# A change to a kernel

A Trainium2 kernel in Tile. Each change is traced through the code before it is run; then its result is given, and at the end why.

## The inputs

From the reference program:

~~~python
kernel_name = 'mk_flamingo_gated_d4_seqx_r4_766c80'
~~~

The reference program's inputs, by name, type and shape:

~~~text
x: float32 [4, 512, 512]
ctx_1024: float32 [4, 512, 256]
fside_BxSx2_0: float32 [4, 512, 2]
g_xattn: float32 [4]
g_ffn: float32 [4]
L0_xattn_Wq: float32 [512, 512]
L0_xattn_bq: float32 [512]
L0_xattn_Wk: float32 [256, 512]
L0_xattn_bk: float32 [512]
L0_xattn_Wv: float32 [256, 512]
L0_xattn_bv: float32 [512]
L0_xattn_Wkv_dca: float32 [256, 1024]
L0_xattn_bkv_dca: float32 [1024]
L0_xattn_qn_w: float32 [32]
L0_xattn_qn_b: float32 [32]
L0_xattn_kn_w: float32 [32]
L0_xattn_kn_b: float32 [32]
L0_xattn_kn_dca_w: float32 [32]
L0_xattn_kn_dca_b: float32 [32]
L0_xattn_Wo: float32 [512, 512]
L0_xattn_bo: float32 [512]
L0_ffn_up_weight: float32 [2048, 512]
L0_ffn_down_weight: float32 [512, 2048]
L0_ffn_up_scale: float32 [2048]
L0_ffn_down_scale: float32 [512]
L0_ffn_output_scale: float32 [1]
L1_xattn_Wq: float32 [128, 256]
L1_xattn_bq: float32 [128]
L1_xattn_Wk: float32 [128, 256]
L1_xattn_bk: float32 [128]
L1_ffn_weight: int8 [512, 512]
L1_ffn_w_scale: float32 [512, 1]
L1_ffn_bias: float32 [512]
L2_xattn_in_proj_w: float32 [512, 256]
L2_xattn_conv_w: float32 [512, 4]
L2_xattn_conv_b: float32 [512]
L2_xattn_x_proj_w: float32 [48, 512]
L2_xattn_dt_proj_w: float32 [512, 16]
L2_xattn_dt_proj_b: float32 [512]
L2_xattn_A_log: float32 [512, 16]
L2_xattn_D: float32 [512]
L2_ffn_gate_w: float32 [8, 512]
L2_ffn_w_gate: float32 [8, 512, 352]
L2_ffn_w_up: float32 [8, 512, 352]
L2_ffn_w_down: float32 [8, 352, 512]
L3_xattn_Wq: float32 [512, 512]
L3_xattn_Wkv: float32 [256, 1024]
L3_xattn_Wout: float32 [512, 512]
L3_xattn_bout: float32 [512]
L3_ffn_Wsh_up: float32 [2, 512, 256]
L3_ffn_Wsh_down: float32 [2, 256, 512]
L3_ffn_Wrt_up: float32 [16, 512, 256]
L3_ffn_Wrt_down: float32 [16, 256, 512]
L3_ffn_W_router: float32 [512, 16]
~~~

## The kernel

This version passes the check below. Parts that the changes do not touch are left out, as marked.

~~~python
import math
from contextlib import ExitStack, contextmanager
import concourse.bass as bass
import concourse.tile as tile
from concourse import mybir
from concourse.masks import make_identity
from concourse._compat import with_exitstack
F32 = mybir.dt.float32
BF16 = mybir.dt.bfloat16
F16 = mybir.dt.float16
I8 = mybir.dt.int8
I32 = mybir.dt.int32
# ... lines 13 to 16 left out
P = 128
NB = 4
S = 512
D = 512
DC = D // P
TB = S // P
NT = NB * TB
# ... lines 24 to 30 left out
            self.end()
        self.waiting.append((f, args))
    def end(self):
        for f, args in self.waiting:
            f(*args)
        self.waiting = []
class Net:
# ... lines 38 to 44 stand in the diff
            tc.tile_pool(name="rows", bufs=1, space=bass.MemoryType.DRAM)
        )
        self.gx = self.const.tile([P, 4], F32, name="gx")
        self.gf = self.const.tile([P, 4], F32, name="gf")
        nc.sync.dma_start(self.gx, a["g_xattn"].partition_broadcast(P))
        nc.sync.dma_start(self.gf, a["g_ffn"].partition_broadcast(P))
        self.x = []
        for b in range(NB):
            for t in range(b * TB, (b + 1) * TB):
                xt = self.const.tile([P, D], F32, name=f"x_{t}")
# ... lines 55 to 60 left out
        nc.gpsimd.affine_select(
            out=self.tri, in_=self.tri, pattern=[[1, P]], compare_op=ALU.is_gt, fill=0.0,
# ... lines 63 to 66 left out
        self.sorted = {}
        for name, blocks in (("s5", NT * 2 + 8), ("s7", NT * 2 + 16)):
            rows = [self.dp.tile([blocks * P, D], F32, name=f"{name}_{k}") for k in ("xs", "ys")]
            self.sorted[name] = (blocks, *rows)
# ... lines 71 to 78 left out
        nc.scalar.activation(self.gf, self.gf, AF.Tanh)
    @contextmanager
    def pools(self, **bufs):
        with ExitStack() as stack:
            for name, n in bufs.items():
                space = {"space": bass.MemoryType.PSUM} if name[0:2] == "ps" else {}
                p = self.tc.tile_pool(name=name, bufs=n, reuse_waits="tile", **space)
                setattr(self, name, stack.enter_context(p))
# ... lines 87 to 104 stand in the diff
        self.nc.sync.dma_start(
            t, self.a["ctxT"][:, b * S : (b + 1) * S].rearrange("(c p) n -> p c n", p=P)
        )
        return t
    def w(self, name):
        return self.wp.tile([P, 2048], F32, tag="w", name=name)
    def u(self, name):
        return self.up.tile([P, 2048], F32, tag="u", name=name)
    def t(self, name):
        return self.tp.tile([P, 512], F32, tag="t", name=name)
# ... lines 115 to 129 left out
    def lnstats(self, name, tiles, key=""):
# ... lines 131 to 134 left out
        for i, x in enumerate(tiles):
# ... lines 136 to 139 left out
        nc.scalar.activation(rs, mv[:, :, 1], AF.Sqrt, bias=self.eps[1e-5])
        nc.vector.reciprocal(rs, rs)
        return mv, rs
    def ln(self, name, tiles, out=None):
# ... lines 144 to 146 left out
        for i, x in enumerate(tiles):
            xl = out[:, i, :] if out is not None else self.t(f"xl_{name}_{i}")
# ... lines 149 to 153 left out
    def lnT(self, name, b, out=None, room=None):
        nc = self.nc
        xl = self.ln(name, self.x[b * TB : (b + 1) * TB], out=out)
        xT = (room or self.u)(f"xT_{name}").rearrange("p (c n) -> p c n", c=DC)
        for c in range(DC):
# ... lines 159 to 162 left out
                )
            self.evict(c, xT[:, c, :], pt)
        return xT
    def transposed(self, name, src, dst, i=0):
        pt = self.mm(f"ptr_{name}")
        for c in range(4):
            self.nc.tensor.transpose(
# ... lines 170 to 204 stand in the diff
        LEAD = 12
        cxs = {0: self.context("s0", 0)}
        wkv = self.w("s0_wkv").rearrange("p (c n) -> p c n", c=CC)
        wq = self.w("s0_wq").rearrange("p (c n) -> p c n", c=DC)
        wd = self.u("s0_wd").rearrange("p (c n) -> p c n", c=CC)
        wo = self.w("s0_wo").rearrange("p (c n) -> p c n", c=DC)
        nc.sync.dma_start(wkv, a["s0_wkv"].rearrange("(c p) n -> p c n", p=P))
# ... lines 212 to 218 left out
        bo = self.bcast("s0_bo", a["s0_bo"])
        fixed = lambda name, shape, dtype=F32: self.gp.tile(shape, dtype, tag=name, name=name)
        bvs = fixed("s0_bvs", [P, 2, 4])
        for i, k in enumerate(("s0_bkv", "s0_bd")):
# ... lines 223 to 226 left out
        for i, k in enumerate(("qn_w", "qn_b", "kn_w", "kn_b", "kn_dca_w", "kn_dca_b")):
            nc.sync.dma_start(nw32[:, i : i + 1], a[k].rearrange("(p o) -> p o", o=1))
        rep = fixed("s0_rep", [HD, 4, HD])
        nc.vector.tensor_copy(
            rep, self.ident[0:HD, 0:HD].unsqueeze(1).to_broadcast([HD, 4, HD])
# ... lines 232 to 244 left out
        def centre(name, v):
# ... lines 246 to 251 left out
            nc.vector.tensor_tensor(v, v, st.unsqueeze(len(shape) - 1).to_broadcast(shape), op=ALU.add)
# ... lines 253 to 261 left out
        def normed(name, v, va, rows=P):
            nc.scalar.activation(va, va, AF.Sqrt, scale=1.0 / HD, bias=self.eps[1e-6][0:rows])
            nc.vector.reciprocal(va, va)
            nc.vector.tensor_tensor(
                v, v, va.unsqueeze(2).to_broadcast([rows, va.shape[1], HD]), op=ALU.mult
            )
        stats, made = {}, {}
        def pieces(b):
# ... lines 270 to 272 left out
            xs = self.x[b * TB : (b + 1) * TB]
            kT, qT = (self.kq.tile([P, 4, S], F32, tag=k, name=f"s0_{k}_{b}") for k in ("kT", "qT"))
            v4 = self.vp.tile([P, TB, D], F32, tag="v", name=f"s0_v_{b}")
# ... lines 276 to 281 left out
            def kv(k):
# ... lines 283 to 285 left out
                for i in range(2):
                    self.chain(
# ... lines 288 to 299 left out
            def turned(k, y, dst, wi):
# ... lines 301 to 305 left out
                for i in range(2):
                    lo = (2 * y + i) * P
                    nc.scalar.activation(
                        dst[:, :, lo : lo + P], pt[:, i], AF.Identity,
                        scale=nw[:, wi : wi + 1], bias=nw[:, wi + 1 : wi + 2],
                    )
            def xT(y):
                if y == 0:
                    mv, rs = stats[b]
                    room["xl"] = []
                    for i, x in enumerate(xs):
# ... lines 317 to 321 left out
                    room["xT"] = self.u(f"s0_xT_{b}").rearrange("p (c n) -> p c n", c=DC)
# ... lines 323 to 331 left out
            def query(y):
# ... lines 333 to 335 left out
                for i in range(2):
                    t = 2 * y + i
                    self.chain(
                        pq[:, i, :],
                        [(room["xT"][:, c, t * P : (t + 1) * P], wq[:, c, :]) for c in range(DC)],
                    )
                nc.vector.tensor_tensor(
                    room["q"][:, y * 1024 : (y + 1) * 1024].rearrange("p (i n) -> p i n", i=2),
                    pq,
                    bq.unsqueeze(1).to_broadcast([P, 2, 512]),
# ... lines 346 to 355 left out
            def short():
# ... lines 357 to 369 left out
                wide = lambda r: r.unsqueeze(2).to_broadcast([P, TB * H, ND])
# ... lines 371 to 395 left out
        def second():
# ... lines 397 to 406 left out
            self.chain(
# ... lines 408 to 432 left out
            for c in range(CC):
                nc.vector.tensor_copy(
                    cr[:, c], cd[:, c].unsqueeze(2).to_broadcast([P, NB, 8, ND])
# ... lines 436 to 438 left out
            for step, base, cm in ((-ND, 0, 1), (ND, ND - 1, -1)):
                nc.gpsimd.affine_select(
                    out=mask, in_=mask, pattern=[[0, 2], [step, 8], [0, HD]],
                    compare_op=ALU.is_ge, fill=0.0, base=base, channel_multiplier=cm,
                )
            vbd = fixed("s0_vbd", [P, NB, D])
            for b in range(NB):
                pv = self.sc(f"s0_pvd_{b}")[:, 0, :]
                self.chain(
                    pv,
# ... lines 449 to 453 left out
                nc.vector.tensor_tensor(vbd[:, b, :], pv, mask, op=ALU.mult)
            made["kbd"], made["vbd"] = kbd, vbd
        maxT = {}
        def maxima():
# ... lines 458 to 475 left out
            for b in range(NB):
                kT, qT = made[b][0:2]
                for g in range(4):
                    nmx = self.s(f"s0_nmx_{b}_{g}", 16, "s0_nmx")
                    for t in range(TB):
                        for y in range(2):
# ... lines 482 to 485 left out
                            parts = []
                            for i in range(2):
                                rows = slice(32 * (2 * y + i), 32 * (2 * y + i + 1))
                                parts.append((
# ... lines 490 to 494 left out
                            def after(ps=ps, nmx=nmx, at=4 * t + 2 * y):
# ... lines 496 to 500 left out
                                freed.append(i.ins)
                            yield parts, freed[-2:-1], after
# ... lines 503 to 506 left out
        def weigh(b, g, k, prs):
# ... lines 508 to 513 left out
            def part(out, lhs):
                parts = []
                for j in range(4):
                    h = slice((4 * g + j) * HD, (4 * g + j + 1) * HD)
                    parts.append((
                        out[HD * j : HD * (j + 1), :], lhs(h), prs[j // 2][0:n, j % 2, :], flags
                    ))
                self.together(parts)
# ... lines 522 to 533 left out
        def summed(b, g, r):
            pd = self.sc(f"s0_pd_{b}_{g}")[:, 0, :]
            nc.tensor.matmul(
                pd, lhsT=made["vbd"][:, b, g * P : (g + 1) * P], rhs=made[b][3][:, g // 2, :],
# ... lines 538 to 540 left out
            nc.vector.scalar_tensor_tensor(
                oTs[b, g], pd, bv[:, g : g + 1], r, op0=ALU.add, op1=ALU.add
# ... lines 543 to 546 left out
        def project(b, y):
            po = self.sc(f"s0_po_{b}_{y}")
            for i in range(2):
                ts = slice((2 * y + i) * P, (2 * y + i + 1) * P)
                self.chain(po[:, i, :], [(oTs[b, g][:, ts], wo[:, g, :]) for g in range(4)])
            for i in range(2):
                t = 2 * y + i
                r = self.t(f"s0_r_{b}_{t}")
                nc.vector.tensor_tensor(r, po[:, i, :], bo, op=ALU.add)
                self.residual(b * TB + t, r, self.gx[:, 0:1])
        def flush(what):
            last, what.waiting = what.waiting, []
            for f, args in last:
# ... lines 560 to 566 left out
        for _ in range(LEAD):
            parts, freed, after = next(beside)
            self.together(parts, freed)
            after()
        for b in range(NB):
# ... lines 572 to 575 left out
            for g in range(4):
                for k in range(TB):
                    n = min(P, M - k * P)
                    prs = [None, None]
                    for i in (1, 0):
                        pl = self.ps4.tile([P, 2, S], F32, tag="pl", name=f"pl_s0_{b}_{g}_{k}_{i}")
                        parts, less = [], []
                        for j in (2 * i, 2 * i + 1):
                            rows = slice(32 * j, 32 * (j + 1))
                            out = pl[0:n, j % 2, :]
                            parts.append((
# ... lines 587 to 593 left out
                        more, freed, after = next(beside, None) or ([], [], None)
                        self.together(parts + more, freed)
                        self.together(less)
# ... lines 597 to 599 left out
                        nc.scalar.activation(prs[i][0:n], pl[0:n], AF.Exp)
                        if after:
                            after()
                        flush((later, behind)[i])
                        if i == 1:
                            behind(weigh, b, g, k, prs, more=True)
                        slot += 1
# ... lines 607 to 612 stand in the diff
    def residual(self, t, r, gate):
# ... lines 614 to 620 stand in the diff
        for c in range(DC):
            t = self.w(f"s1_wu_{c}")
            nc.sync.dma_start(t, a["s1_upT"][c * P : (c + 1) * P, :])
            nc.scalar.activation(t, t, AF.Sign)
            wu.append(t)
        wd = []
        for c in range(4):
# ... lines 628 to 632 left out
            nc.scalar.activation(t, t, AF.Sign)
            wd.append(v)
        us = self.s("s1_us", FC)
        nc.sync.dma_start(us, a["s1_us"].rearrange("(f p) -> p f", p=P))
        ds = self.bcast("s1_ds", a["s1_ds"])
        osc = self.s("s1_os", 1)
        nc.sync.dma_start(osc, a["s1_os"].partition_broadcast(P))
# ... lines 640 to 645 stand in the diff
            if f2 == 0:
                accs[i] = [self.mm(f"s1_acc_{i}_{t}") for t in range(HT)]
# ... lines 648 to 667 stand in the diff
                if i % 2 and f2 == 0 and b + 1 < NB:
                    xTs[b + 1] = self.lnT(f"s1_{b + 1}", b + 1)
# ... lines 670 to 678 stand in the diff
                    f = 2 * f2 + j
                    nc.scalar.activation(
# ... lines 681 to 687 stand in the diff
        wqk = self.w("s2_w")[:, 0 : CC * 256].rearrange("p (c n) -> p c n", c=CC)
        nc.sync.dma_start(wqk, a["s2_w"].rearrange("(c p) n -> p c n", p=P))
        bqk = self.s("s2_b", 2)
        nc.sync.dma_start(bqk, a["s2_b"].rearrange("(k p) -> p k", p=P))
        for b in range(NB):
            qk = []
            cx = self.context("s2", b)
            for i in range(2):
                pq = self.mm(f"s2_pq_{b}_{i}")
                self.chain(
# ... lines 698 to 707 left out
            for m in range(TB):
# ... lines 709 to 716 left out
                nc.scalar.activation(at, pe, AF.Exp, bias=nmx, accum_out=sm)
# ... lines 718 to 721 left out
            aside(2)
            for t in range(TB):
                po = self.mm(f"s2_po_{b}_{t}")
                self.chain(
                    po, [(xT[:, k, t * P : (t + 1) * P], aT[:, k, :]) for k in range(TB)]
                )
                self.residual(b * TB + t, po, self.gx[:, 1:2])
    def s3(self, aside):
        nc, a = self.nc, self.a
        MAGIC = 1.5 * 2.0**23
        w8 = self.wp.tile([P, DC, 128], I32, tag="w", name="s3_w8")
        nc.sync.dma_start(w8, a["s3_wT"].rearrange("(c p) n -> p c n", p=P))
        w = self.wp.tile([P, DC, 512], BF16, tag="w", name="s3_w")
        nc.vector.tensor_copy(w, w8.bitcast(I8))
        wsc = self.bcast("s3_wsc", a["s3_wsc"])
        bias = self.bcast("s3_bias", a["s3_bias"])
        for b in range(NB):
            xl = self.ln(f"s3_{b}", self.x[b * TB : (b + 1) * TB])
            aside(1)
# ... lines 741 to 748 left out
            for t in range(TB):
# ... lines 750 to 757 left out
                for c in range(DC):
# ... lines 759 to 763 left out
                self.chain(po, [(qT[:, c * P : (c + 1) * P], w[:, c, :]) for c in range(DC)])
# ... lines 765 to 769 left out
                nc.vector.tensor_tensor(h, r, bias, op=ALU.add)
                self.residual(b * TB + t, h, self.gf[:, 1:2])
    def states(self):
        nc, a = self.nc, self.a
        N, EC = 16, DC
# ... lines 775 to 777 left out
        wx = fixed("s4_wx", [P, EC, 3 * N])
        for i in range(3):
            nc.sync.dma_start(
                wx[:, :, i * N : (i + 1) * N],
                a["s4_xT"].rearrange("(c p) n -> p c n", p=P)[:, :, 32 * i : 32 * i + N],
            )
        wdt = fixed("s4_wdt", [N, 512])
        nc.sync.dma_start(wdt, a["s4_dtT"])
        cw = fixed("s4_cw", [P, EC, 4])
        nc.sync.dma_start(cw, a["s4_cw"].rearrange("(c p) k -> p c k", p=P))
        vec = fixed("s4_vec", [P, 3, EC])
        for i, k in enumerate(("s4_cb", "s4_dtb", "s4_D")):
            nc.sync.dma_start(vec[:, i, :], a[k].rearrange("(c p) -> p c", p=P))
        am = fixed("s4_A", [P, EC, N])
# ... lines 792 to 794 left out
        names = (("dl", 512), ("du", 512), ("u", 512), ("bc", 2 * N), ("y", 512))
        rows = [
            {k: self.dp.tile([n, S], F32, name=f"s4_{k}_{b}") for k, n in names} for b in range(NB)
        ]
        self.out4 = [r["y"] for r in rows]
        pre = lambda name: self.psb.tile([P, S], F32, tag="pre", name=f"s4_{name}")
        def pieces(b):
            part = lambda k, e: rows[b][k][e * P : (e + 1) * P, :]
            room = {}
            def channels(e):
                if e == 0:
                    room["cx"] = self.context("s4", b)
                    room["u"] = self.up.tile([P, EC, S], F32, tag="u4", name=f"s4_u_{b}", bufs=1)
                pi = pre(f"pi_{b}_{e}")
# ... lines 809 to 814 stand in the diff
                nc.scalar.copy(xp[:, 3 : S + 3], pi)
                xc = self.t(f"s4_xc_{b}_{e}")
                nc.vector.tensor_scalar(xc, xp[:, 0:S], cw[:, e, 0:1], None, op0=ALU.mult)
                for k in range(1, 4):
                    nc.vector.scalar_tensor_tensor(
                        xc, xp[:, k : S + k], cw[:, e, k : k + 1], xc, op0=ALU.mult, op1=ALU.add
                    )
                u = room["u"][:, e, :]
                nc.scalar.activation(u, xc, AF.Silu, bias=vec[:, 0, e : e + 1])
# ... lines 824 to 844 stand in the diff
                    nc.vector.scalar_tensor_tensor(z, z1, -1.0, z, op0=ALU.add, op1=ALU.subtract)
                for z1 in z1s:
                    nc.scalar.activation(z1, z1, AF.Ln)
                for e, v, z, z1 in zip(es, vs, zs, z1s):
                    nc.vector.tensor_tensor(z1, z1, z, op=ALU.subtract)
                    nc.vector.tensor_tensor(v, v, z1, op=ALU.add)
                    nc.sync.dma_start(part("dl", e), v)
                    nc.vector.tensor_tensor(z1, v, room["u"][:, e, :], op=ALU.mult)
                    nc.sync.dma_start(part("du", e), z1)
# ... lines 854 to 860 stand in the diff
                self.qp.tile([P, S], F32, tag=k, name=f"s4_{k}_{b}_{e}_{n}", bufs=bufs)
                for k, bufs in (("B", 4), ("C", 5), ("da", 2), ("h", 7))
            )
            db = self.psb.tile([P, S], F32, tag="db", name=f"s4_db_{b}_{e}_{n}")
            for t, i in ((br, n), (cr, N + n)):
                nc.sync.dma_start(t, rows[b]["bc"][i, :].partition_broadcast(P))
            nc.vector.tensor_tensor(db, br, du, op=ALU.mult)
# ... lines 868 to 871 left out
        def summed(n, hs, y):
            parts = []
            for i, h in enumerate(hs):
                for r in range(2):
                    at = r if i == 0 else 1 - r
                    k = slice(64 * r, 64 * (r + 1))
                    parts.append((
# ... lines 879 to 888 stand in the diff
                got = {}
                for k in ("dl", "du", "u"):
                    got[k] = self.qp.tile(
                        [P, S], F32, tag=f"r{k}", name=f"s4_r{k}_{b}_{e}", bufs=1 + (k != "u")
                    )
                    nc.sync.dma_start(got[k], rows[b][k][e * P : (e + 1) * P, :])
                y = self.psb.tile([P, 2, S], F32, tag="y", name=f"s4_y_{b}_{e}")
                waiting = []
                for n in range(0, N, 2):
# ... lines 898 to 901 left out
                    if todo and n % 6 == 2:
                        todo.pop(0)()
                    yield
# ... lines 905 to 908 left out
                nc.vector.scalar_tensor_tensor(
                    u, u, vec[:, 2, e : e + 1], y[:, 0, :], op0=ALU.mult, op1=ALU.add
# ... lines 911 to 913 left out
    def s4(self):
        nc = self.nc
        EC = DC
        for b in range(NB):
            y = self.w(f"s4_y4_{b}").rearrange("p (c n) -> p c n", c=EC)
            nc.sync.dma_start(y, self.out4[b].rearrange("(c p) n -> p c n", p=P))
            g4 = self.w(f"s4_g_{b}")
            g = g4.rearrange("p (c n) -> p c n", c=EC)
            self.ln(f"s4_{b}", self.x[b * TB : (b + 1) * TB], out=g)
            nc.scalar.activation(g4, g4, AF.Silu)
            for e in range(EC):
                nc.vector.tensor_tensor(g[:, e, :], g[:, e, :], y[:, e, :], op=ALU.mult)
            for t in range(TB):
                pt = self.mm(f"s4_pt_{b}_{t}")
                for e in range(EC):
# ... lines 929 to 931 left out
                self.residual(b * TB + t, pt, self.gx[:, 2:3])
    def top2(self, name, xl, wr, E, keep=None):
        nc = self.nc
        pr = self.mm(f"{name}_pr")
        for b in range(NB):
            xT = self.lnT(f"{name}_{b}", b, out=xl[b])
            if keep is not None:
                keep.append(xT)
            for t in range(b * TB, (b + 1) * TB):
                self.chain(
                    pr[:, t * E : (t + 1) * E],
                    [
                        (xT[:, c, (t % TB) * P : (t % TB + 1) * P], wr[:, c, :])
                        for c in range(DC)
# ... lines 946 to 948 left out
        wide = lambda v: v.unsqueeze(2).to_broadcast([P, NT, E])
# ... lines 950 to 952 left out
        down = down.unsqueeze(1).to_broadcast([P, NT, E])
        big = lambda k: self.sp.tile([P, NT * E], F32, tag=f"top_{k}", name=f"{name}_{k}", bufs=1)
        row = lambda k: self.sp.tile([P, NT], F32, tag=f"row_{k}", name=f"{name}_{k}", bufs=1)
        p, q = three(big("p")), three(big("q"))
        m = row("m")
# ... lines 958 to 964 left out
        for i in range(2):
            top = row(f"top{i}")
# ... lines 967 to 982 left out
    def places(self, name, hots, E):
        nc = self.nc
        blocks = self.sorted[name][0]
# ... lines 986 to 988 left out
        room = self.u(f"{name}_room")
        hot, keep, cnt, upto = (room[:, 256 * k : 256 * k + NT * E] for k in range(4))
        nc.vector.tensor_tensor(t3(hot), hots[0], hots[1], op=ALU.add)
        before = self.mm(f"{name}_before")[:, 0 : NT * E]
        inside = self.mm(f"{name}_inside")[:, 0 : NT * E]
        nc.tensor.matmul(before, lhsT=self.tri, rhs=hot, start=True, stop=True)
# ... lines 995 to 1012 left out
        js = tmp("js", blocks)
        nc.gpsimd.iota(
            js, pattern=[[1, blocks]], base=0, channel_multiplier=0,
            allow_small_or_imprecise_dtypes=True,
        )
        le = room[:, 1024 : 1024 + blocks * E].rearrange("p (j e) -> p j e", e=E)
        nc.vector.tensor_tensor(
            le,
            end.unsqueeze(1).to_broadcast([P, blocks, E]),
            js.unsqueeze(2).to_broadcast([P, blocks, E]),
            op=ALU.is_le,
        )
        of = tmp("of", blocks)
        nc.vector.tensor_reduce(of, le, axis=AX.X, op=ALU.add)
        ofi = self.sp.tile([P, blocks], I32, tag="pl_ofi", name=f"{name}_ofi", bufs=1)
        nc.vector.tensor_scalar(ofi, of, float(E - 1), None, op0=ALU.min)
        nc.vector.tensor_tensor(nb, end, nb, op=ALU.subtract)
        nc.vector.tensor_scalar(nb, nb, float(P), None, op0=ALU.mult)
        nc.vector.tensor_tensor(upto, upto, cnt, op=ALU.subtract)
        nc.vector.tensor_tensor(
            u3, u3, nb.unsqueeze(2).to_broadcast([P, E, NT]), op=ALU.add
# ... lines 1034 to 1046 left out
    def scatter(self, name, rows, places):
        nc, tc = self.nc, self.tc
        xs = self.sorted[name][1]
        done = []
        for t in range(NT):
            for ati in places:
                i = nc.gpsimd.indirect_dma_start(
                    out=xs,
# ... lines 1055 to 1058 left out
                for other in done:
                    tc.declare_no_dep(i.ins, other.ins, reason="no two scatters write the same row")
                done.append(i)
    def block(self, name, j):
        if j % 4 == 0:
            self.rows = self.u(f"{name}_xb_{j}").rearrange("p (k n) -> p k n", k=4)
            self.nc.gpsimd.dma_start(
                self.rows,
                self.sorted[name][1][j * P : (j + 4) * P, :].rearrange("(k p) n -> p k n", p=P),
            )
        xT = self.t(f"{name}_xbT_{j}").rearrange("p (c n) -> p c n", c=DC)
# ... lines 1070 to 1073 left out
    def put(self, name, j, po):
# ... lines 1075 to 1077 left out
        if j % 4 == 3:
            self.nc.gpsimd.dma_start(
                self.sorted[name][2][(j - 3) * P : (j + 1) * P, :].rearrange(
# ... lines 1081 to 1084 left out
    def gather(self, name, places, weights):
        nc = self.nc
        for t in range(NT):
            for i, (ati, w) in enumerate(zip(places, weights)):
                y = self.t(f"{name}_g_{t}_{i}")
                nc.gpsimd.indirect_dma_start(
                    out=y,
                    out_offset=None,
                    in_=self.sorted[name][2],
                    in_offset=bass.IndirectOffsetOnAxis(ap=ati[:, t : t + 1].bitcast(U32), axis=0),
                )
                self.residual(t, y, w[:, t : t + 1])
    def s5(self):
        nc, a = self.nc, self.a
        E, I = 8, 352
        parts = [(0, P), (P, P), (2 * P, I - 2 * P)]
        wr = self.const.tile([P, DC, E], F32, name="s5_wr")
# ... lines 1102 to 1108 left out
        wt = self.gated("s5", hots, tops, m, self.gf[:, 2:3])
        places, ofi = self.places("s5", hots, E)
        self.scatter("s5", [xl[t // TB][:, t % TB, :] for t in range(NT)], places)
        for j in range(self.sorted["s5"][0]):
            e = self.expert(ofi, j, E)
            one = bass.ds(e, 1)
            wg = self.w(f"s5_wg_{j}")[:, 0 : DC * I].rearrange("p (c n) -> p c n", c=DC)
            nc.sync.dma_start(wg, a["s5_wg"][one].rearrange("e (c p) n -> p (e c) n", p=P))
            wu = self.w(f"s5_wu_{j}")[:, 0 : DC * I].rearrange("p (c n) -> p c n", c=DC)
            nc.sync.dma_start(wu, a["s5_wu"][one].rearrange("e (c p) n -> p (e c) n", p=P))
# ... lines 1119 to 1127 left out
            for i, ww in enumerate((wg, wu)):
                for k, (lo, n) in enumerate(parts):
                    self.chain(
                        pg[0:n, i, k * P : (k + 1) * P],
                        [(ww[:, c, lo : lo + n], xT[:, c, :]) for c in range(DC)],
                    )
            g = self.t(f"g_s5_{j}")
            last = parts[2][1]
            for rows, cols in ((P, slice(0, 2 * P)), (last, slice(2 * P, 3 * P))):
                nc.scalar.activation(g[0:rows, cols], pg[0:rows, 0, cols], AF.Silu)
                nc.vector.tensor_tensor(
                    g[0:rows, cols], g[0:rows, cols], pg[0:rows, 1, cols], op=ALU.mult
                )
            po = self.mm(f"s5_po_{j}")
            self.chain(
                po, [(g[0:n, k * P : (k + 1) * P], wd[0:n, k, :]) for k, (_, n) in enumerate(parts)]
# ... lines 1144 to 1146 left out
    def s6(self):
        nc, a = self.nc, self.a
        H, HD = 32, 16
        wq = self.w("s6_wq").rearrange("p (c n) -> p c n", c=DC)
        wkv = self.w("s6_wkv").rearrange("p (c n) -> p c n", c=CC)
        wo = self.w("s6_wo").rearrange("p (c n) -> p c n", c=DC)
# ... lines 1153 to 1155 left out
        bo = self.bcast("s6_bo", a["s6_bo"])
# ... lines 1157 to 1165 left out
        for name, shift in (("cos", 0.25), ("sin", 0.0)):
            an = self.const.tile([P, NT * 8], F32, name=f"s6_{name}")
            v = an.rearrange("p (t k f) -> p t k f", k=2, f=4)
            for k in range(2):
                nc.vector.tensor_tensor(
                    v[:, :, k, :],
                    pos[:, :, k : k + 1].to_broadcast([P, NT, 4]),
                    fr.unsqueeze(1).to_broadcast([P, NT, 4]),
# ... lines 1174 to 1187 left out
        def rope(name, ps, t, fill):
            out = self.rp.tile([P, H, 32], F32, tag="r", name=f"rope_{name}")
            nc.gpsimd.memset(out[:, :, 16:32], 0.0)
            if fill:
                nc.gpsimd.memset(out[:, :, 16:17], fill)
            x = ps.rearrange("p (m h k) -> p m h k", m=2, h=H)
            cos, sin = (v[:, t, :].unsqueeze(1).to_broadcast([P, H, 8]) for v in trig)
# ... lines 1195 to 1223 left out
        def pieces(b):
# ... lines 1225 to 1231 left out
            xs = self.x[b * TB : (b + 1) * TB]
            room = {}
            cols = lambda k: slice(k * P, (k + 1) * P)
            def key(k):
                pkv = self.sc(f"s6_pkv_{b}_{k}")
                for i in range(2):
                    half = slice(512 * i, 512 * (i + 1))
                    self.chain(
                        pkv[:, i, :], [(cx[:, c, cols(k)], wkv[:, c, half]) for c in range(CC)]
# ... lines 1241 to 1245 left out
            def keyT(k):
                headsT(
                    f"s6k_{b}_{k}", room.pop(("k", k)),
                    lambda y, pt: nc.scalar.mul(kT[y][:, :, cols(k)], pt, HD**-0.5),
                )
            def xT(y):
                if y == 0:
                    mv, rs = stats[b]
                    room["xl"] = []
                    for i, x in enumerate(xs):
# ... lines 1256 to 1260 left out
                    room["xT"] = self.up.tile([P, DC, S], F32, tag="xT", name=f"s6_xT_{b}")
                pt = self.sc(f"s6_ptx_{b}_{y}")
                for i in range(2):
                    for t in range(TB):
                        nc.tensor.transpose(
                            pt[:, i, cols(t)], room["xl"][t][:, cols(2 * y + i)], self.ident
                        )
                nc.scalar.copy(room["xT"][:, 2 * y : 2 * y + 2, :], pt)
            def query(t):
                pq = self.mm(f"s6_pq_{b}_{t}")
                self.chain(pq, [(room["xT"][:, c, cols(t)], wq[:, c, :]) for c in range(DC)])
                room["q", t] = rope(f"q_{b}_{t}", pq, b * TB + t, None)
            def queryT(t):
                headsT(
                    f"s6q_{b}_{t}", room.pop(("q", t)),
                    lambda y, pt: nc.scalar.copy(qT[y][:, :, cols(t)], pt),
# ... lines 1277 to 1288 left out
        def maxima():
# ... lines 1290 to 1301 left out
            for b in range(NB):
                kT, qT = made[b][0:2]
                for g in range(8):
                    for t in range(TB):
                        for y in range(2):
# ... lines 1307 to 1310 left out
                            parts = []
                            for i in range(2):
                                rows = slice(32 * (2 * y + i), 32 * (2 * y + i + 1))
                                parts.append((
# ... lines 1315 to 1319 left out
                            def after(ps=ps, dst=top[g % 2][:, t, 2 * y : 2 * y + 2, 16:17]):
# ... lines 1321 to 1324 left out
                                freed.append(i.ins)
                            yield parts, freed[-2:-1], after
# ... lines 1327 to 1330 left out
        def flush(what):
            last, what.waiting = what.waiting, []
            for f, args in last:
                f(*args)
        def weigh(b, g, k, prs):
# ... lines 1336 to 1338 left out
            parts = []
            for j in range(4):
                h = 4 * g + j
                parts.append((
# ... lines 1343 to 1347 left out
            self.together(parts)
# ... lines 1349 to 1352 left out
        def norm(b, g, oT):
            if g == 0:
                o4s[b] = self.up.tile([P, TB, D], F32, tag="o", name=f"s6_o_{b}")
# ... lines 1356 to 1363 left out
            nc.vector.tensor_tensor(
                o4s[b][:, :, 64 * g : 64 * (g + 1)].rearrange("p t (h d) -> p t h d", d=HD),
                v[:, :, :, 0:16],
                ri.to_broadcast([P, TB, 4, HD]),
# ... lines 1368 to 1371 left out
        def project(b, t):
            oT = self.t(f"s6_oTT_{b}_{t}").rearrange("p (c n) -> p c n", c=DC)
# ... lines 1374 to 1377 left out
        def projected(b, t, oT):
            po = self.mm(f"s6_po_{b}_{t}")
            self.chain(po, [(oT[:, c, :], wo[:, c, :]) for c in range(DC)])
            rr = self.t(f"s6_rr_{b}_{t}")
            nc.vector.tensor_tensor(rr, po, bo, op=ALU.add)
            self.residual(b * TB + t, rr, self.gx[:, 3:4])
# ... lines 1384 to 1388 left out
        for _ in range(LEAD):
            parts, freed, after = next(beside)
            self.together(parts, freed)
            after()
        for b in range(NB):
# ... lines 1394 to 1397 left out
            for g in range(8):
                y, gi = g // 4, g % 4
                for k in range(TB):
                    prs = [None, None]
                    for i in (1, 0):
                        pl = self.ps4.tile([P, 2, S], F32, tag="pl", name=f"pl_s6_{b}_{g}_{k}_{i}")
                        parts = []
                        for j in (2 * i, 2 * i + 1):
                            rows = slice(32 * j, 32 * (j + 1))
                            parts.append((
# ... lines 1408 to 1412 left out
                        more, freed, after = next(beside, None) or ([], [], None)
                        self.together(parts + more, freed)
# ... lines 1415 to 1418 left out
                        if after:
                            after()
# ... lines 1421 to 1426 left out
                        while i == 0 and todo and (count - len(todo)) * room < slot * count:
                            todo.pop(0)()
# ... lines 1429 to 1432 left out
    def s7(self):
        nc, a = self.nc, self.a
        ESH, ERT, I = 2, 16, 256
        wr = self.const.tile([P, DC, ERT], F32, name="s7_wr")
# ... lines 1437 to 1440 left out
        wt = self.gated("s7", hots, tops, m, self.gf[:, 3:4])
        places, ofi = self.places("s7", hots, ERT)
        self.scatter("s7", [xl[t // TB][:, t % TB, :] for t in range(NT)], places)
        def weights(name, up, dn):
            w = self.w(f"s7_w_{name}")
            wu = w[:, 0:1024].rearrange("p (c n) -> p c n", c=DC)
            wd = w[:, 1024:2048].rearrange("p (c n) -> p c n", c=2)
            nc.sync.dma_start(wu, up.rearrange("e (c p) n -> p (e c) n", p=P))
            nc.sync.dma_start(wd, dn.rearrange("e (c p) n -> p (e c) n", p=P))
            return wu, wd
        for e in range(ESH):
            wu, wd = weights(f"sh{e}", a["s7_su"][e : e + 1], a["s7_sd"][e : e + 1])
            for b in range(NB):
                ph = self.sc(f"s7_ph_{e}_{b}")
                for i in range(2):
                    self.chain(
                        ph[:, i, :],
                        [(wu[:, c, i * P : (i + 1) * P], xT[b][:, c, :]) for c in range(DC)],
                    )
                hT = []
                for i in range(2):
                    h = self.t(f"s7_h_{e}_{b}_{i}")
                    nc.scalar.activation(h, ph[:, i, :], AF.Gelu)
                    hT.append(h)
                for t in range(TB):
                    po = self.mm(f"s7_po_{e}_{b}_{t}")
                    self.chain(
                        po, [(hT[i][:, t * P : (t + 1) * P], wd[:, i, :]) for i in range(2)]
                    )
                    self.residual(b * TB + t, po, self.gf[:, 3:4])
        for j in range(self.sorted["s7"][0]):
            one = bass.ds(self.expert(ofi, j, ERT), 1)
            wu, wd = weights(f"rt{j}", a["s7_ru"][one], a["s7_rd"][one])
            xb = self.block("s7", j)
            ph = self.mm(f"s7_ph_{j}")
            for i in range(2):
                self.chain(
                    ph[:, i * P : (i + 1) * P],
                    [(wu[:, c, i * P : (i + 1) * P], xb[:, c, :]) for c in range(DC)],
                )
            h = self.t(f"s7_hb_{j}")[:, 0 : 2 * P]
            nc.scalar.activation(h, ph[:, 0 : 2 * P], AF.Gelu)
            po = self.mm(f"s7_pb_{j}")
            self.chain(po, [(h[:, i * P : (i + 1) * P], wd[:, i, :]) for i in range(2)])
# ... lines 1485 to 1487 left out
def kernel_body(ctx: ExitStack, tc: tile.TileContext, a: dict, out: bass.AP):
    net = Net(ctx, tc, a)
    with net.pools(
        gp=1, cp=1, wp=3, kq=2, vp=2, up=3, bp=3, tp=6, sp=2, ps4=1, ps2=2, ps1=1
    ):
        net.s0()
    with net.pools(cp=2, wp=8, up=2, bp=3, tp=8, sp=2, gp=1, qp=3, ps1=4, psb=1):
        states = net.states()
        def aside(n):
# ... lines 1497 to 1503 stand in the diff
            pass
        net.s4()
    with net.general():
        net.s5()
    with net.pools(cp=1, wp=3, kq=4, vp=2, up=1, rp=2, tp=6, bp=1, sp=2, ps4=1, ps2=2, ps1=1):
        net.s6()
    with net.general():
        net.s7()
    for t in range(NT):
        tc.nc.sync.dma_start(out[t * P : (t + 1) * P, :], net.x[t])
def lay_out(i):
# ... lines 1515 to 1518 left out
    pairs = lambda v: np.moveaxis(v.reshape(-1, 32, 8, 2), 3, 1).reshape(-1, 512)
    xp = np.zeros((512, 80), np.float32)
    for k in range(3):
        xp[:, 32 * k : 32 * k + 16] = i["L2_xattn_x_proj_w"].T[:, 16 * k : 16 * k + 16]
    a = {
# ... lines 1524 to 1558 left out
        "s6_wq": pairs(i["L3_xattn_Wq"]),
        "s6_wkv": np.concatenate([pairs(i["L3_xattn_Wkv"][:, :512]), i["L3_xattn_Wkv"][:, 512:]], 1),
# ... lines 1561 to 1571 left out
def kernel(**inputs):
# ... lines 1573 to 1582 left out
    out = nc.dram_tensor("out_x", (NB * S, D), F32, kind="ExternalOutput").ap()
# ... lines 1584 to 1586 left out
    return np.asarray(r.results[0]["out_x"]).reshape(NB, S, D)
~~~

## The check

Each version is built for the chip and then run in the instruction-level simulator with its race detector on. The run must end, and the outputs must be finite and agree with the reference within bounds. A version can fail by a data race, a semaphore race, a deadlock, NaN or inf, wrong values, a read of memory that it has not written, or a refusal by the build. The simulator fills memory that was never written with NaN and refuses most reads of bytes that still belong to an earlier tile. Tile gives a tile its slot at its first write; tiles of one tag take their slots in the order in which the code first writes them, while other ready work may be reordered; a deadlock over slots is found when the kernel is built.

## Change 1, to the kernel above

~~~diff
--- before.py
+++ after.py
@@ -38,7 +38,6 @@
     def __init__(self, ctx, tc, a):
         self.nc, self.tc, self.a = tc.nc, tc, a
         self.last = None
-        self.main = None
         nc = self.nc
         self.const = ctx.enter_context(tc.tile_pool(name="const", bufs=1))
         self.dp = ctx.enter_context(
@@ -87,18 +86,16 @@
             yield
     def general(self):
         return self.pools(cp=2, wp=8, up=7, bp=6, tp=7, sp=2, ps2=2, ps1=4)
-    def zeros(self, after):
-        zero = self.t("zero")
-        i = self.nc.gpsimd.memset(zero, 0.0)
-        self.tc.add_manual_dep(
-            i.ins, after.ins.name,
-            mybir.DependencyInfo(mybir.DependencyClass.Sync, mybir.DependencyReason.DATA),
-            reason="zeros after the first loads",
-        )
+    def fill(self, row, after):
         for blocks, xs, _ in self.sorted.values():
-            self.nc.gpsimd.dma_start(
+            i = self.nc.gpsimd.dma_start(
                 xs.rearrange("(j p) n -> p j n", p=P),
-                zero.unsqueeze(1).to_broadcast([P, blocks, D]),
+                row.unsqueeze(1).to_broadcast([P, blocks, D]),
+            )
+            self.tc.add_manual_dep(
+                i.ins, after.name,
+                mybir.DependencyInfo(mybir.DependencyClass.Sync, mybir.DependencyReason.DATA),
+                reason="after the first loads",
             )
     def context(self, name, b):
         t = self.cp.tile([P, CC, S], F32, tag="ctx", name=f"ctx_{name}_{b}")
@@ -170,35 +167,35 @@
                 pt[:, c * P : (c + 1) * P], src[:, c * P : (c + 1) * P], self.ident
             )
         self.evict(i, dst, pt.rearrange("p (c n) -> p c n", c=4))
-    def chain(self, out, pairs):
+    def chain(self, out, pairs, tied=False):
         for i, (l, r) in enumerate(pairs):
             ins = self.nc.tensor.matmul(
                 out, lhsT=l, rhs=r, start=(i == 0), stop=(i == len(pairs) - 1)
             ).ins
-        return ins
-    def together(self, products, after=(), order=()):
+            if tied:
+                self.tie(ins)
+    def tie(self, ins):
+        if self.last is not None:
+            self.tc.add_manual_dep(
+                ins, self.last.name,
+                mybir.DependencyInfo(mybir.DependencyClass.NoSync, mybir.DependencyReason.DATA),
+                reason="order of products",
+            )
+        self.last = ins
+    def together(self, products, after=()):
         tc = self.tc
         for i, (out, l, r, flags) in enumerate(products):
             with ExitStack() as stack:
                 if i:
                     stack.enter_context(tc.high_priority())
                 ins = self.nc.tensor.matmul(out, lhsT=l, rhs=r, **flags).ins
-            info = lambda c: mybir.DependencyInfo(c, mybir.DependencyReason.DATA)
-            if self.last is not None:
+            self.tie(ins)
+            for other in after if i == 0 else ():
                 tc.add_manual_dep(
-                    ins, self.last.name, info(mybir.DependencyClass.NoSync),
-                    reason="order of products",
-                )
-            if i == 0:
-                for other in order:
-                    tc.add_manual_dep(
-                        ins, other.name, info(mybir.DependencyClass.NoSync), reason="not sooner"
-                    )
-                for other in after:
-                    tc.add_manual_dep(
-                        ins, other.name, info(mybir.DependencyClass.Sync), reason="start together"
-                    )
-            self.last = ins
+                    ins, other.name,
+                    mybir.DependencyInfo(mybir.DependencyClass.Sync, mybir.DependencyReason.DATA),
+                    reason="start together",
+                )
     def s0(self):
         nc, a = self.nc, self.a
         H, HD, M, ND = 16, 32, 496, 16
@@ -607,6 +604,8 @@
                         while todo and (count - len(todo)) * room < slot * count:
                             todo.pop(0)()
             assert not todo
+            if b == 0:
+                self.fill(bo, self.last)
         while behind.waiting:
             flush(behind)
             flush(later)
@@ -614,7 +613,7 @@
         return self.nc.vector.scalar_tensor_tensor(
             self.x[t], r, gate, self.x[t], op0=ALU.mult, op1=ALU.add
         )
-    def s1(self, aside):
+    def s1(self, states, aside):
         nc, a = self.nc, self.a
         FC = 2048 // P
         wu = []
@@ -640,6 +639,7 @@
         nc.vector.tensor_scalar(ds, ds, osc, None, op0=ALU.mult)
         behind = Behind()
         xTs = {0: self.lnT("s1_0", 0)}
+        next(states)
         accs = {}
         HT = TB // 2
         def down(i, f2, hT):
@@ -648,20 +648,19 @@
             for j in range(2):
                 f = 2 * f2 + j
                 for t in range(HT):
-                    nc.tensor.matmul(
+                    ins = nc.tensor.matmul(
                         accs[i][t],
                         lhsT=hT[:, j, t * P : (t + 1) * P],
                         rhs=wd[f // 4][:, f % 4, :],
                         start=(f == 0),
                         stop=(f == FC - 1),
-                    )
+                    ).ins
+                    self.tie(ins)
             if f2 == FC // 2 - 1:
                 for t in range(HT):
                     r = self.t(f"s1_r_{i}_{t}")
                     nc.vector.tensor_tensor(r, accs[i][t], ds, op=ALU.mult)
-                    last = self.residual(i * HT + t, r, self.gf[:, 0:1])
-                if i == 1:
-                    self.zeros(last)
+                    self.residual(i * HT + t, r, self.gf[:, 0:1])
         for i in range(2 * NB):
             b, cols = i // 2, slice(i % 2 * HT * P, (i % 2 + 1) * HT * P)
             for f2 in range(FC // 2):
@@ -670,9 +669,11 @@
                 ph = self.mm(f"s1_ph_{i}_{f2}").rearrange("p (j n) -> p j n", j=2)
                 for j in range(2):
                     fs = slice((2 * f2 + j) * P, (2 * f2 + j + 1) * P)
-                    self.main = self.chain(
-                        ph[:, j, :], [(wu[c][:, fs], xTs[b][:, c, cols]) for c in range(DC)]
+                    self.chain(
+                        ph[:, j, :], [(wu[c][:, fs], xTs[b][:, c, cols]) for c in range(DC)],
+                        tied=True,
                     )
+                aside(1)
                 behind.end()
                 hT = self.t(f"s1_hT_{i}_{f2}").rearrange("p (j n) -> p j n", j=2)
                 for j in range(2):
@@ -681,7 +682,7 @@
                         hT[:, j, :], ph[:, j, :], AF.Relu, scale=us[:, f : f + 1]
                     )
                 behind(down, i, f2, hT, more=True)
-                aside(2)
+                aside(1)
         behind.end()
     def s2(self, aside):
         nc, a = self.nc, self.a
@@ -809,6 +810,7 @@
                 self.chain(
                     pi,
                     [(wi[:, c, e * P : (e + 1) * P], room["cx"][:, c, :]) for c in range(CC)],
+                    tied=True,
                 )
                 xp = self.tp.tile([P, S + 3], F32, tag="t", name=f"s4_xp_{b}_{e}")
                 nc.gpsimd.memset(xp[:, 0:3], 0.0)
@@ -824,21 +826,21 @@
                 nc.sync.dma_start(part("u", e), u)
             def low():
                 pd = pre(f"pd_{b}")[0 : 3 * N]
-                self.chain(pd, [(wx[:, e, :], room["u"][:, e, :]) for e in range(EC)])
+                self.chain(pd, [(wx[:, e, :], room["u"][:, e, :]) for e in range(EC)], tied=True)
                 room["low"] = self.t(f"s4_low_{b}")
                 nc.scalar.copy(room["low"][0 : 3 * N], pd)
                 nc.sync.dma_start(rows[b]["bc"], room["low"][N : 3 * N])
+            def raw(e):
+                pv = pre(f"pv_{b}_{e}")
+                self.chain(pv, [(wdt[:, e * P : (e + 1) * P], room["low"][0:N])], tied=True)
+                bias = vec[:, 1, e : e + 1]
+                room["v", e], room["z", e] = (self.t(f"s4_{k}_{b}_{e}") for k in ("v", "z"))
+                nc.scalar.activation(room["z", e], pv, AF.Abs, bias=bias)
+                nc.scalar.activation(room["v", e], pv, AF.Relu, bias=bias)
             def delta(es):
-                vs, zs, z1s = ([self.t(f"s4_{k}_{b}_{e}") for e in es] for k in ("v", "z", "z1"))
-                for i, e in enumerate(es):
-                    pv = pre(f"pv_{b}_{e}")
-                    nc.tensor.matmul(
-                        pv, lhsT=wdt[:, e * P : (e + 1) * P], rhs=room["low"][0:N],
-                        start=True, stop=True,
-                    )
-                    bias = vec[:, 1, e : e + 1]
-                    nc.scalar.activation(zs[i], pv, AF.Abs, bias=bias)
-                    nc.scalar.activation(vs[i], pv, AF.Relu, bias=bias)
+                raw(es[1])
+                vs, zs = ([room.pop((k, e)) for e in es] for k in ("v", "z"))
+                z1s = [self.t(f"s4_z1_{b}_{e}") for e in es]
                 for z, z1 in zip(zs, z1s):
                     nc.scalar.activation(z, z, AF.Exp, scale=-1.0)
                     nc.vector.tensor_scalar(z1, z, 1.0, None, op0=ALU.add)
@@ -854,7 +856,7 @@
             return (
                 [lambda e=e: channels(e) for e in range(EC)]
                 + [low]
-                + [lambda: delta((0, 1)), lambda: delta((2, 3))]
+                + [lambda: raw(0), lambda: delta((0, 1)), lambda: raw(2), lambda: delta((2, 3))]
             )
         def state(b, e, n, dl, du):
             br, cr, da, h = (
@@ -879,10 +881,11 @@
                         y[64 * at : 64 * (at + 1), i, :], self.ident[k, k], h[k, :],
                         dict(start=(n == 0), stop=(n == N - 2)),
                     ))
-            self.together(parts, order=[self.main] if self.main else [])
+            self.together(parts)
+        yield
         for piece in pieces(0):
             piece()
-            yield
+        yield
         for b in range(NB):
             todo = pieces(b + 1) if b + 1 < NB else []
             for e in range(EC):
@@ -1497,7 +1500,8 @@
             with tc.high_priority(offset=-4000):
                 for _ in range(n):
                     next(states, None)
-        net.s1(aside)
+        next(states)
+        net.s1(states, aside)
         net.s2(aside)
         net.s3(aside)
         for _ in states:
~~~

### Trace

**Step 1. Inventory.**
- `__init__`: `self.main` goes.
- `zeros` becomes `fill(row, after)`: no memset and no "t" tile. Two gpsimd DMAs write DRAM `xs` of "s5" (40 blocks) and "s7" (48 blocks) from `row`, with a Sync edge from each DMA to `after`.
- `chain` gains `tied` and returns nothing. `tie` adds a NoSync edge to `self.last`. `together` loses `order`.
- `s0`: after b == 0, `self.fill(bo, self.last)`.
- `s1`: takes `states`, calls `next(states)` after the first `lnT`, ties the up and down products, and splits `aside(2)` into two `aside(1)`.
- `states`: the "pre" chains are tied; `raw(e)` is split from `delta`, so v and z ("t" tag) live across pieces. One `yield` precedes `pieces(0)` and one follows all of it.
- Main body: `next(states)` before `s1`.

**Step 2. Names.** Does any printed line still use a removed name? `self.main` and `zeros` appear only in removed lines. The printed `together` calls pass `parts`, `freed` or nothing, never `order`. The old return of `chain` was used only for `self.main`. `self.last` holds an `.ins`, so `after.name` and `self.last.name` both suit it. `last = self.residual(...)` goes together with its only reader.

**Step 3. The fill's source.** Who writes `bo`, and what shape is it? `bo = self.bcast("s0_bo", a["s0_bo"])` loads it, and `nc.vector.tensor_tensor(r, po[:, i, :], bo, op=ALU.add)` uses it against [P, 512], so `row.unsqueeze(1).to_broadcast([P, blocks, D])` matches as zero's [P, 512] did. The body of `bcast` is left out, but `project` reads `bo` for every b, so it stays live past b == 0. The DMA is one more traced reader; the slot can go to a later tile only after it ends.

**Step 4. The fill's values.** Can a bias row in place of zero reach an output? `scatter` writes the token rows over it. `block` reads whole blocks, so padding rows now go through the experts as the finite bias. In `chain(po, [(g...)...])` each row is its own output row, so a padding row cannot mix into a token row. `gather` reads only the rows in `places`, the same indices the scatter wrote. The values stay inside padding rows, and no byte is left unwritten, because the destination rearrangement covers all `blocks * P` rows.

**Step 5. Order of fill against scatter.** Could the scatter land before the fill? `declare_no_dep` pairs only one scatter with another from `done`; the fill is not in that list, so the write-after-write edge on the DRAM tile remains. The added Sync edge leads to an earlier matmul, so it makes no cycle.

**Step 6. Generator count.** The first `next(states)` runs the setup up to the bare `yield`; the second, in `s1`, runs `pieces(0)` up to the second `yield`. The remaining yields are 4 b × 4 e × 8 n = 128. `s1` makes 8 × 8 × 2 = 128 `aside(1)` steps, so the last tail falls to later asides or to `for _ in states`. Pieces pop at n = 2, 8, 14: three per e, 12 per b, against 4 + 1 + 4 = 9 pieces. All nine are popped by n = 14 of e = 2, before b + 1 starts reading its rows.

**Step 7. "t" slots, tp = 8.** Do v and z held across pieces overfill the tag? `low` stays live from its piece to `raw(3)`.
- `pieces(0)`: at `delta((0, 1))` the live tiles are low, v0, z0, v1, z1 and two z1s: 7.
- i = 1, f2 = 0, at `lnT`: 16 asides are done, so b = 0 has finished the yields of e = 0 and 1. Six pops are done: channels 0 to 3, low, raw(0). Live: low, v0, z0 = 3; `hT` of (0, 7), still waiting in `behind`, makes 4; the four `xl` tiles make 8. It fits exactly.
- Aside 18 (e = 2, n = 2) is the second aside of (1, 0). `down(0, 7)` has run and `hT(1, 0)` is live. `delta((0, 1))` has 7, plus 1 = 8.
- `raw(2)` comes at e = 2, n = 8, a mid aside: one older `hT` plus low, v2, z2 = 4. `delta((2, 3))` at n = 14 gives 7, as `low` is last read in `raw(3)`, before the z1s are first written.
- i = 3 and i = 5 come after 48 and 80 asides, the same phase with b = 1 and 2. At i = 7, `b + 1 < NB` is false.

The maximum is 8 of 8. Lines 144 to 153 of `ln` are partly left out; the printed part shows one "t" tile per x.

**Step 8. Ties and slots together.** Can a tie to a low-priority product close a cycle? Each `tie` points to a product issued earlier in code order. Each tag is first written in code order, and step 7 shows code order alone never needs a ninth "t" tile. The earliest unfinished instruction therefore has its dependencies done and a slot free.
- "pre" has one slot: pi, pd and each pv are read by their activations within the same piece, before the next "pre" write.
- "mm" has four: two `accs`, plus `ph`. At a change of i, `down(i-1, 7)` reads its accumulators before `down(i, 0)` creates new ones. The split `aside(1)` uses no mm tile.
- "y" has one slot, and its last products come before the next e in code order, though lines 898 to 901 and 905 to 908 are left out.

Low priority delays a tied product; it does not block it.

**Step 9. PE conflicts.** Could a tied chain beside `summed` share a bank from another row tile? "pre", "y" and the mm tiles are separate live PSUM tiles, in separate banks. Inside `summed`, for bank i the row tiles r = 0 and 1 write opposite 64-partition halves, so their quadrants are disjoint. The start flags are as before: `start=(n == 0)` covers each half of each bank once. The Trainium skill's PSUM page says `first_mm` clears only the bank and quadrants it writes, so neither half clears the other.

**Step 10. raw and delta data.** `delta(es)` calls `raw(es[1])`; `raw(es[0])` was the preceding piece, so all four keys exist before `room.pop`. Abs and Relu read `pv` with the same bias as before, and `room["low"][0:N]` was written by `low`. The z1s are still named per e, and `zip(es, vs, zs, z1s)` keeps order. The DRAM writes `dl` and `du` are unchanged.

**Step 11. PSUM and SBUF space.** No pool count or tile shape changes; the "zero" tile goes away.

**Step 12. Weighing.** No certain fault was found. The riskiest change is v and z held across pieces, at exactly 8 of 8 "t" slots beside `lnT`; it closes on `tp=8` in the second `net.pools` call. The riskiest new access is the fill's read of `bo`, closed by the later `project` reads that keep it live and by the traced release. What risk remains is a deadlock through unseen lines that use one more "t" tile. The forecast is a pass.

Verdict before the run: it passes the check (chance of passing: 83 in 100).

### Result

The version passed the check.

## Why change 1 passed

A near version produced NaN or inf:

~~~text
NonfiniteError: s5_xs_106 has 60416 nan elements, 23.046875%
~~~

From that version to this one:

~~~diff
--- before.py
+++ after.py
@@ -87,4 +87,15 @@
     def general(self):
         return self.pools(cp=2, wp=8, up=7, bp=6, tp=7, sp=2, ps2=2, ps1=4)
+    def fill(self, row, after):
+        for blocks, xs, _ in self.sorted.values():
+            i = self.nc.gpsimd.dma_start(
+                xs.rearrange("(j p) n -> p j n", p=P),
+                row.unsqueeze(1).to_broadcast([P, blocks, D]),
+            )
+            self.tc.add_manual_dep(
+                i.ins, after.name,
+                mybir.DependencyInfo(mybir.DependencyClass.Sync, mybir.DependencyReason.DATA),
+                reason="after the first loads",
+            )
     def context(self, name, b):
         t = self.cp.tile([P, CC, S], F32, tag="ctx", name=f"ctx_{name}_{b}")
@@ -594,4 +605,6 @@
                             todo.pop(0)()
             assert not todo
+            if b == 0:
+                self.fill(bo, self.last)
         while behind.waiting:
             flush(behind)
~~~

The place most easily broken is the DRAM tile `xs`. `scatter` writes only token rows, two per token over `places`, yet `block` loads whole blocks, `self.sorted[name][1][j * P : (j + 4) * P, :]`, so padding rows are read too.

The near version lacks `fill` and its call, and its message counts 60416 nan elements as 23.046875% of what was read. That makes 262144 elements, which is 4 · 128 · 512, exactly one such load. 60416 / 512 is 118 whole rows. These are likely padding rows that nothing wrote; the message names `s5_xs_106` but not the reading instruction.

The rule comes from the check's text: memory never written holds NaN. Here `xs.rearrange("(j p) n -> p j n", p=P)` covers all `blocks * P` rows, from `row.unsqueeze(1).to_broadcast([P, blocks, D])`, and `self.fill(bo, self.last)` issues it in `s0`, ahead of both scatters in code order. In the kernel before the change `zeros` did the same with a zeroed tile, called from `s1`.

The bias is harmless as filler. It is finite, each padding row stays its own output row in the experts' products, and `gather` fetches only rows named in `places`. `declare_no_dep` pairs a scatter only with earlier scatters in `done`, so it does not release the order of fill and scatter.

On a chip. No chip run of this version is shown, and a pass in the simulator leaves that open.

The trace in hindsight. Step 4 decided it: it asked whether a bias row can reach an output and noted that the fill covers all `blocks * P` rows, which is what the near version's NaN shows to be needed. Step 5 adds the order against the scatter.

Recounted: 40 and 48 blocks, 128 state yields against 128 asides, 8 of 8 "t" slots at `lnT` and at `delta((0, 1))`.

Step 12 ranked the "t" slots as the riskiest change and only the read of `bo` as the riskiest access, not the coverage of `xs`. Steps 7 and 8 rested partly on left-out lines of `ln` and `states`; the pass settles that the build found no slot deadlock. No second fault was named.

To carry over. When a change moves or replaces the initial fill of a buffer that is scattered into sparsely and read back in whole blocks, check that the new fill still covers every row, comes before the scatter, and holds finite values in rows that no result uses.
